# Start-up loads: order of the input and weight DMAs across the SP and Activation queues, and the semaphores that gate the first projections

A Trainium2 kernel in raw Bass, reviewed for correctness before it was run.

## The reference

~~~python
import numpy as np
import jax
import jax.numpy as jnp
def _softmax(x, axis=-1):
    return jax.nn.softmax(x, axis=axis)
def _gelu(x):
    return jax.nn.gelu(x, approximate=True)
def _silu(x):
    return jax.nn.silu(x)
def _sigmoid(x):
    return jax.nn.sigmoid(x)
def _layernorm(x, axis=-1, eps=1e-05):
    m = jnp.mean(x, axis=axis, keepdims=True)
    v = jnp.var(x, axis=axis, keepdims=True)
    return (x - m) / jnp.sqrt(v + eps)
def _scatter_add(tgt, idx, src, axis=0):
    return tgt.at[idx].add(src)
def _segment_sum(src, seg, n):
    return jax.ops.segment_sum(src, seg, n)
kernel_name = 'mk_prb_d1_jaxref_r8_c2dca7'
def setup_inputs(seed: int=0):
    np.random.seed(seed)
    _w = jnp.asarray
    def _L0_attn_setup():
        import math
        import jax, jax.numpy as jnp
        import numpy as np
        B, S, D, H = (1, 256, 256, 16)
        HD = D // H
        SCALE = HD ** (-0.5)
        EPS = 1e-05
        def _layernorm(y, w, b):
            mu = jnp.mean(y, -1, keepdims=True)
            var = jnp.mean((y - mu) ** 2, -1, keepdims=True)
            return (y - mu) * jax.lax.rsqrt(var + EPS) * w + b
        key = jax.random.key(seed)
        ks = jax.random.split(key, 8)
        std = D ** (-0.5)
        return {'x': jax.random.normal(ks[0], (B, S, D), jnp.float32), 'wq': jax.random.normal(ks[1], (D, D), jnp.float32) * std, 'wk': jax.random.normal(ks[2], (D, D), jnp.float32) * std, 'wv': jax.random.normal(ks[3], (D, D), jnp.float32) * std, 'wg': jax.random.normal(ks[4], (D, D), jnp.float32) * std, 'wo': jax.random.normal(ks[5], (D, D), jnp.float32) * std, 'ln_w': jnp.ones((D,), jnp.float32), 'ln_b': jnp.zeros((D,), jnp.float32)}
    _L0_attn_in = _L0_attn_setup()
    def _L0_ffn_setup():
        import jax, jax.numpy as jnp
        import numpy as np
        B, S, H = (1, 64, 256)
        I = 192
        E = 32
        K = 4
        SCALE = 1.8
        key = jax.random.key(seed)
        ks = jax.random.split(key, 9)
        init = lambda k, shape: jax.random.normal(k, shape, jnp.float32) * (1.0 / np.sqrt(shape[-1]))
        return {'x': jax.random.normal(ks[0], (B, S, H), jnp.float32), 'router_w': init(ks[1], (E, H)), 'router_b': jnp.zeros((E,), jnp.float32), 'gate_w': init(ks[2], (E, I, H)), 'up_w': init(ks[3], (E, I, H)), 'down_w': init(ks[4], (E, H, I)), 'shared_gate_w': init(ks[5], (I, H)), 'shared_up_w': init(ks[6], (I, H)), 'shared_down_w': init(ks[7], (H, I))}
    _L0_ffn_in = _L0_ffn_setup()
    _d = {'L0_attn_x': _L0_attn_in['x'], 'L0_attn_wq': _L0_attn_in['wq'], 'L0_attn_wk': _L0_attn_in['wk'], 'L0_attn_wv': _L0_attn_in['wv'], 'L0_attn_wg': _L0_attn_in['wg'], 'L0_attn_wo': _L0_attn_in['wo'], 'L0_attn_ln_w': _L0_attn_in['ln_w'], 'L0_attn_ln_b': _L0_attn_in['ln_b'], 'L0_ffn_router_w': _L0_ffn_in['router_w'], 'L0_ffn_router_b': _L0_ffn_in['router_b'], 'L0_ffn_gate_w': _L0_ffn_in['gate_w'], 'L0_ffn_up_w': _L0_ffn_in['up_w'], 'L0_ffn_down_w': _L0_ffn_in['down_w'], 'L0_ffn_shared_gate_w': _L0_ffn_in['shared_gate_w'], 'L0_ffn_shared_up_w': _L0_ffn_in['shared_up_w'], 'L0_ffn_shared_down_w': _L0_ffn_in['shared_down_w']}
    _x0 = _d['L0_attn_x']
    _d['L0_attn_x'] = jax.random.normal(jax.random.fold_in(jax.random.key(seed), 1), (2, 512, 256), dtype=_x0.dtype)
    del _x0
    return _d
def reference(L0_attn_x, L0_attn_wq, L0_attn_wk, L0_attn_wv, L0_attn_wg, L0_attn_wo, L0_attn_ln_w, L0_attn_ln_b, L0_ffn_router_w, L0_ffn_router_b, L0_ffn_gate_w, L0_ffn_up_w, L0_ffn_down_w, L0_ffn_shared_gate_w, L0_ffn_shared_up_w, L0_ffn_shared_down_w):
    def _L0_attn_ref(x, wq, wk, wv, wg, wo, ln_w, ln_b):
        import math
        import jax, jax.numpy as jnp
        import numpy as np
        B, S, D, H = (1, 256, 256, 16)
        HD = D // H
        SCALE = HD ** (-0.5)
        EPS = 1e-05
        def _layernorm(y, w, b):
            mu = jnp.mean(y, -1, keepdims=True)
            var = jnp.mean((y - mu) ** 2, -1, keepdims=True)
            return (y - mu) * jax.lax.rsqrt(var + EPS) * w + b
        bsz, seq_len, dim = x.shape
        def proj(w):
            return (x @ w.T).reshape(bsz, seq_len, H, HD).transpose(0, 2, 1, 3)
        q, k, v = (proj(wq), proj(wk), proj(wv))
        attn = jnp.einsum('bhid,bhjd->bhij', q, k) * SCALE
        gammas = 1.0 - jnp.exp(jnp.linspace(math.log(1 / 32), math.log(1 / 64), H)).astype(x.dtype)
        dist = jnp.arange(seq_len)[:, None] - jnp.arange(seq_len)[None, :]
        decay = gammas[:, None, None] ** jnp.abs(dist)[None]
        causal = (dist >= 0).astype(x.dtype)[None]
        scores = attn * (decay * causal)[None]
        y = jnp.einsum('bhij,bhjd->bhid', scores, v)
        y = y.transpose(0, 2, 1, 3).reshape(bsz, seq_len, dim)
        y = _layernorm(y, ln_w, ln_b)
        g = jax.nn.silu(x @ wg.T)
        return y * g @ wo.T
    def _L0_ffn_ref(x, router_w, router_b, gate_w, up_w, down_w, shared_gate_w, shared_up_w, shared_down_w):
        import jax, jax.numpy as jnp
        import numpy as np
        B, S, H = (1, 64, 256)
        I = 192
        E = 32
        K = 4
        SCALE = 1.8
        b, s, h = x.shape
        xf = x.reshape(-1, h).astype(jnp.float32)
        logits = xf @ router_w.T + router_b
        top_vals, top_idx = jax.lax.top_k(logits, K)
        rw = jax.nn.softmax(top_vals, axis=-1) * SCALE
        combine = jnp.einsum('tke,tk->te', jax.nn.one_hot(top_idx, E, dtype=xf.dtype), rw)
        g = jax.nn.silu(jnp.einsum('th,eih->tei', xf, gate_w))
        u = jnp.einsum('th,eih->tei', xf, up_w)
        routed = jnp.einsum('tei,ehi,te->th', g * u, down_w, combine)
        sg = jax.nn.silu(xf @ shared_gate_w.T)
        su = xf @ shared_up_w.T
        shared = sg * su @ shared_down_w.T
        return (routed + shared).reshape(b, s, h)
    x = L0_attn_x
    xn = _layernorm(x, axis=-1)
    x = x + _L0_attn_ref(xn, L0_attn_wq, L0_attn_wk, L0_attn_wv, L0_attn_wg, L0_attn_wo, L0_attn_ln_w, L0_attn_ln_b) + _L0_ffn_ref(xn, L0_ffn_router_w, L0_ffn_router_b, L0_ffn_gate_w, L0_ffn_up_w, L0_ffn_down_w, L0_ffn_shared_gate_w, L0_ffn_shared_up_w, L0_ffn_shared_down_w)
    return x
_drawn_inputs = setup_inputs
def setup_inputs(seed=0):
    import zlib
    import numpy as np
    out = dict(_drawn_inputs(seed))
    spreads = {'L0_attn_ln_w': (1.0, 0.2), 'L0_attn_ln_b': (0.0, 0.1), 'L0_ffn_router_b': (0.0, 0.1)}
    factors = {}
    for name, (base, spread) in spreads.items():
        noise = np.random.default_rng([zlib.crc32(name.encode()), seed]).standard_normal(out[name].shape)
        drawn = base * np.exp(spread * noise) if base else spread * noise
        out[name] = jnp.asarray(drawn.astype(out[name].dtype))
    for name, factor in factors.items():
        out[name] = (out[name] * factor).astype(out[name].dtype)
    return out
~~~

## The kernel before

This version passed the check below.

Parts that the change does not touch are left out, as marked.

~~~python
from contextlib import ExitStack
import numpy as np
import concourse.bass as bass
from concourse import mybir
F32 = mybir.dt.float32
BF16 = mybir.dt.bfloat16
U32 = mybir.dt.uint32
I32 = mybir.dt.int32
ALU = mybir.AluOpType
ACT = mybir.ActivationFunctionType
AX_X = mybir.AxisListType.X
P = 128
BATCH, SEQ, D = 2, 512, 256
TOK = BATCH * SEQ
NT = TOK // P
CPB = SEQ // P
KT = D // P
H, HD = 16, 16
HG = P // HD
SCALE = HD ** -0.5
EPS = 1e-5
E, TOPK, I = 32, 4, 192
I2 = I - P
RSCALE = 1.8
RSQRT_MAGIC = 0x5F3759DF
EW = KT * 2 * I + D
ROWS = TOK * TOPK
RING = 4
NB = -(-(E + (ROWS - 1) // P) // RING) * RING
FEWEST = E // RING
STRIDE = 4
LAST_MIXED = 4
MAXB = TOK // P
NA = NT * TOPK
LATE = 15
Q_FIRST = 2
Q_LATE = (LATE + 1) // RING
Q_END = NB // RING
T_RANK, T_INVERT, T_EXPERT = 1, 4, 5
DVE_PARTS, POOL_TILES = (((1, 0, D), (2, 0, D)), ((4, 0, D), (5, 0, D)), ((7, 0, D // 2), (7, D // 2, D))), (0, 3, 6)
TOTAL_ORDER = (1, 2, 0, 4, 5, 3, 6, 7)
WARM_UP = 16
LAG = 7
C_ID = 0
C_BM = C_ID + P
C_QD = C_BM + P
C_KD = C_QD + KT * P
C_GC = C_KD + H
C_PM = C_GC + KT
C_IO = C_PM + 2
C_PI = C_IO + P
C_FILL = C_PI + 1
C_TK = C_FILL + 1
C_LT = C_TK + NA
C_END = C_LT + P
# ... lines 56 to 83 left out
def build(nc, x, consts, decay, w_router, w_qkvg, w_out, w_sgu, w_sd1, w_sd2, lnwb, rbias, w_exp, w_exp2, xn_rows, y_rows, out):
    with ExitStack() as ctx:
        def sb(name, shape, dt=F32):
            return ctx.enter_context(nc.sbuf_tensor(name, shape, dt))
        def sem(name):
            return ctx.enter_context(nc.semaphore(name))
        w1 = sb("w1", [P, E * EW])
        w2 = sb("w2", [P, E * D])
        free1, free2 = [LATE * EW], [LATE * D]
        def early(*shape, dt=F32, of=w1, free=free1):
            n = int(np.prod(shape)) * mybir.dt.size(dt) // 4
            ap = of[:, free[0]:free[0] + n]
            free[0] += n
            assert free[0] <= of.shape[1]
            if dt != F32:
                ap = ap.bitcast(dt)
            if len(shape) == 2:
                ap = ap.rearrange("p (a b) -> p a b", a=shape[0])
            return ap
        x_sb = sb("x_sb", [P, NT, D])
        cst = sb("cst", [P, C_END])
        rw = sb("rw", [P, NA])
        codes = sb("codes", [P, NB + RING, 2], U32)
        eid_row = sb("eid_row", [1, NB + 1], I32)
        VG = HG * (P + HD)
        vz = early(KT * VG)
        xn = vz[:, 0:NT * D].rearrange("p (t d) -> p t d", t=NT)
        xnT = early(KT, TOK)
        dec = early(H * P)
        wqkvg = early(KT, 4 * D)
        st = early(H * P)
        wo = early(KT, D)
        wsgu = early(KT, 2 * I)
        wsd1 = early(D)
        lnw = early(D)
        lnb = early(D)
        wr = early(KT, E)
        rb = early(E)
        qk = early(2, 4 * P)
        qe = early(2, KT * P)
        qo = early(2, KT * P)
        qd = early(2, KT * P)
        v = early(2, D)
        wsd2 = sb("wsd2", [I2, D])
        stats = sb("stats", [P, NT, 6])
        mv = sb("mv", [P, NT, 2])
        rstd = sb("rstd", [P, NT])
        var = sb("var", [P, NT])
        newton = sb("newton", [P, NT])
        half_v = sb("half_v", [P, NT])
        gate = early(3, D)
        ktok = sb("ktok", [P, D])
        state_mem = sb("state_mem", [P, 2 * KT * P])
        state = state_mem[:, 0:KT * P]
        pmask = state_mem[:, KT * P:2 * KT * P]
        ystats = sb("ystats", [P, 6])
        ymv = sb("ymv", [P, 2])
        yrstd = sb("yrstd", [P, 1])
        yn = sb("yn", [P, 2, D])
        z1 = sb("z1", [P, D])
        z = early(2, D)
        sgs = sb("sgs", [P, I])
        hs = sb("hs", [P, 2, I])
        yT = sb("yT", [P, KT * P])
        zT = sb("zT", [P, KT * P])
        hT1 = sb("hT1", [P, P])
        hT2 = sb("hT2", [I2, P])
        logits = sb("logits", [P, NT, E])
        top = sb("top", [P, NT, 8])
        topi = sb("topi", [P, NT, 8], U32)
        topf = sb("topf", [P, NT, TOPK])
        ex = sb("ex", [P, NT, TOPK])
        exs = sb("exs", [P, NT])
        chosen = sb("chosen", [P, NA, E], BF16)
        mask = sb("mask", [P, NT, E], BF16)
        lt_bf = sb("lt_bf", [P, P], BF16)
        ones_bf = sb("ones_bf", [P, P], BF16)
        ranks = sb("ranks", [P, NT, E])
        counts = sb("counts", [P, E])
        over = sb("over", [P, E, MAXB - 1], BF16)
        nblk = sb("nblk", [P, E])
        ends = sb("ends", [P, E])
        ones_e = sb("ones_e", [P, E])
        base = sb("base", [P, E])
        slot_k = sb("slot_k", [P, NA])
        slot_i = sb("slot_i", [P, NA], U32)
        blk_i = sb("blk_i", [P, NA], U32)
        pos_i = sb("pos_i", [P, NA], U32)
        blk_f = sb("blk_f", [P, NA])
        pos_f = sb("pos_f", [P, NA])
        prod = early(NA, E, of=w2, free=free2)
        pos_hot = early(NA, P, dt=BF16, of=w2, free=free2)
        blk_hot = early(NA, NB, dt=BF16, of=w2, free=free2)
        loop_mem = sb("loop_mem", [P, RING * D + 2 * KT * P + 2 * I + 2 * NB])
        blk_code = loop_mem[:, 0:NA * NB].bitcast(BF16).rearrange("p (a b) -> p a b", a=NA)
        xg = sb("xg", [P, RING, D])
        xbT = sb("xbT", [P, 2, KT * P])
        eh = state_mem[:, 0:2 * I].rearrange("p (a b) -> p a b", a=2)
        gidx = sb("gidx", [P, RING], U32)
        sidx = sb("sidx", [P, RING], U32)
        ysb = loop_mem[:, 0:RING * D].rearrange("p (a b) -> p a b", a=RING)
        ehT = loop_mem[:, RING * D:RING * D + 2 * KT * P].rearrange("p (a b) -> p a b", a=2)
        sil = loop_mem[:, RING * D + 2 * KT * P:RING * D + 2 * KT * P + 2 * I].rearrange("p (a b) -> p a b", a=2)
        back = w1[:, 0:NA * D].rearrange("p (t k d) -> p t k d", t=NT, k=TOPK)
        inv = sb("inv", [P, 2 * NB])
        unused = sb("unused", [P, NB])
        code_f = sb("code_f", [P, NB])
        le = sb("le", [P, E])
        rounds_i = sb("rounds_i", [1, 1], I32)
        eid = sb("eid", [P, 1])
        bank = [ctx.enter_context(nc.psum_tensor(f"bank{i}", [P, 512], F32)) for i in range(8)]
        ps_tr, ps_qk, ps_vg, ps_sg, ps_s0, ps_s1, ps_y, ps_po = bank
        ps_s = [ps_s0, ps_s1]
        ps_xt, ps_gu, ps_eht, ps_dn = [ps_qk, ps_vg], [ps_sg, ps_s0], [ps_s1, ps_tr], [ps_po, ps_y]
        ident = cst[:, C_ID:C_ID + P]
        x_in = [sem(f"x_in{i}") for i in range(NT // 2)]
        c_in = sem("c_in")
        r_in = sem("r_in")
        w_in = sem("w_in")
        wqk_in = sem("wqk_in")
        wq_in = sem("wq_in")
        d_in = sem("d_in")
        dve_step = sem("dve_step")
        pool_seq = sem("pool_seq")
        xn_done = sem("xn_done")
        xnT_ps = sem("xnT_ps")
        xnT_sb = sem("xnT_sb")
        lg_ps = sem("lg_ps")
        lg_sb = sem("lg_sb")
        qk_ps = sem("qk_ps")
        qk_sb = sem("qk_sb")
        q_ready = sem("q_ready")
        vz_sb = sem("vz_sb")
        yt_sb = sem("yt_sb")
        yt_ps = sem("yt_ps")
        vg_ps = sem("vg_ps")
        vg_sb = sem("vg_sb")
        sg_ps = sem("sg_ps")
        sgs_sb = sem("sgs_sb")
        hs_sb = sem("hs_sb")
        sc_ps = sem("sc_ps")
        sc_sb = sem("sc_sb")
        kt_ps = sem("kt_ps")
        kt_sb = sem("kt_sb")
        pr_ps = sem("pr_ps")
        st_sb = sem("st_sb")
        y_ps = sem("y_ps")
        yn_sb = sem("yn_sb")
        z_sb = sem("z_sb")
        trb_ps = sem("trb_ps")
        trb_sb = sem("trb_sb")
        o_ps = sem("o_ps")
        res_sb = sem("res_sb")
        out_done = sem("out_done")
        xn_out = sem("xn_out")
        we_in = sem("we_in")
        wl_in = [sem(f"wl_in{i}") for i in range(2)]
        ones_sb = sem("ones_sb")
        pool_cst = sem("pool_cst")
        soft_in = sem("soft_in")
        soft_ex = sem("soft_ex")
        mask_sb = sem("mask_sb")
        rank_ps = sem("rank_ps")
        rank_sb = sem("rank_sb")
        hot_sb = sem("hot_sb")
        inv_ps = sem("inv_ps")
        inv_sb = sem("inv_sb")
        eid_ps = sem("eid_ps")
        eid_in = sem("eid_in")
        eid_sb = sem("eid_sb")
        gidx_sb = sem("gidx_sb")
        pool_go = sem("pool_go")
        tok_in = [sem(f"tok_in{i}") for i in range(RING)]
        xt_ps = sem("xt_ps")
        xt_sb = sem("xt_sb")
        gu_ps = sem("gu_ps")
        sil_sb = sem("sil_sb")
        eh_sb = sem("eh_sb")
        eht_ps = sem("eht_ps")
        eht_sb = sem("eht_sb")
        dn_ps = sem("dn_ps")
        ys_sb = sem("ys_sb")
        sent = [sem(f"sent{i}") for i in range(RING)]
        back_in = [sem(f"back_in{i}") for i in range(NT)]
        wtd_sb = sem("wtd_sb")
        tot_sb = [sem(f"tot_sb{i}") for i in range(NT)]
        block = ctx.enter_context(nc.Block())
        x_v = x.rearrange("b (t p) d -> p (b t) d", p=P)
        out_v = out.rearrange("b (t p) d -> p (b t) d", p=P)
        def states_before(t):
            return sum(1 for u in range(t) if u % CPB < CPB - 1)
        def need(eng, semaphore, value):
            if not isinstance(value, int) or value > 0:
                eng.wait_ge(semaphore, value)
        def filled_rounds(eng):
            eng.wait_ge(eid_sb, 1)
            return FEWEST + eng.value_load(eid_row[0:1, NB:NB + 1], min_val=0, max_val=Q_END - FEWEST)
        def expert_loop(eng, step, first, finish_first_phase, await_late=None):
            for i in range(first, RING * Q_FIRST):
                step(i // RING, i % RING, i)
                if i == LAST_MIXED:
                    finish_first_phase()
            with eng.Fori(Q_FIRST, Q_LATE) as q:
                for u in range(RING):
                    step(q, u, None)
            with eng.Fori(Q_LATE, FEWEST, 2) as q2:
                for q in (q2, q2 + 1):
                    if await_late:
                        await_late(q)
                    for u in range(RING):
                        step(q, u, None)
            rounds = filled_rounds(eng)
            for start in range(FEWEST, Q_END, STRIDE):
                with eng.If(rounds > start):
                    with eng.Fori(start, start + STRIDE) as q:
                        with eng.If(q < rounds):
                            for u in range(RING):
                                step(q, u, None)
            for u in range(3):
                step(rounds, u, NB + u)
        def live(i, stage):
            return i is None or 0 <= i - stage < NB
        @block.sync
        def _(sp):
            for u in range(NT // 2):
                if u == 2:
                    sp.dma_start(wqkvg[:, :, 0:2 * D], w_qkvg[:, :, 0:2 * D]).then_inc(wqk_in, 16)
                s = slice(2 * u, 2 * u + 2)
                sp.dma_start(x_sb[:, s, :], x_v[:, s, :]).then_inc(x_in[u], 16)
            sp.dma_start(wqkvg[:, :, 2 * D:4 * D], w_qkvg[:, :, 2 * D:4 * D]).then_inc(wq_in, 16)
            sp.dma_start(wsgu[:, :, :], w_sgu).then_inc(wq_in, 16)
            sp.dma_start(dec[:, :], decay).then_inc(d_in, 16)
            for half in range(2):
                s = slice(half * NT // 2, (half + 1) * NT // 2)
                sp.wait_ge(xn_done, (half + 1) * NT // 2)
                sp.dma_start(xn_rows.rearrange("(t p) d -> p t d", p=P)[:, s, :], xn[:, s, :]).then_inc(xn_out, 16)
            for e in range(0, LATE, 5):
                sp.dma_start(w1[:, e * EW:(e + 5) * EW], w_exp[:, e * EW:(e + 5) * EW]).then_inc(we_in, 16)
            sp.dma_start(w2[0:I2, 0:LATE * D], w_exp2[:, 0:LATE * D]).then_inc(we_in, 16)
            sp.wait_ge(xn_out, 32)
            sp.wait_ge(res_sb, NT)
            sp.dma_start(w2[0:I2, LATE * D:E * D], w_exp2[:, LATE * D:E * D]).then_inc(wl_in[0], 16)
            for n, e in enumerate(range(LATE, E), 1):
                if n >= 2:
                    sp.wait_ge(wl_in[n % 2], 16 * (n // 2))
                sp.dma_start(w1[:, e * EW:(e + 1) * EW], w_exp[:, e * EW:(e + 1) * EW]).then_inc(wl_in[n % 2], 16)
            rounds = filled_rounds(sp)
            for s in range(RING):
                sp.wait_ge(sent[s], 16 * rounds)
            y_v = y_rows.rearrange("(k t p) d -> t p k d", t=NT, p=P)
            for t in range(NT):
                sp.dma_start(back[:, t], y_v[t]).then_inc(back_in[t], 16)
            for t in TOTAL_ORDER:
                sp.wait_ge(tot_sb[t], sum(n == t for pair in DVE_PARTS for n, _, _ in pair) + (t in POOL_TILES))
                sp.dma_start(out_v[:, t, :], x_sb[:, t, :]).then_inc(out_done, 16)
            sp.wait_ge(out_done, 16 * NT)
        @block.scalar
        def _(act):
            act.dma_start(cst[:, :], consts).then_inc(c_in, 16)
            act.wait_ge(ones_sb, 1)
            nc.scalar.activation(sgs[:, 0:1], ones_bf[:, 0:1], ACT.Silu)
            act.dma_start(wr[:, :, :], w_router).then_inc(r_in, 16)
            act.dma_start(rb[:, :], rbias.partition_broadcast(P)).then_inc(r_in, 16)
            act.dma_start(wo[:, :, :], w_out).then_inc(w_in, 16)
            act.dma_start(wsd1[:, :], w_sd1).then_inc(w_in, 16)
            act.dma_start(wsd2[:, :], w_sd2).then_inc(w_in, 16)
            act.dma_start(lnw[:, :], lnwb[0].partition_broadcast(P)).then_inc(w_in, 16)
            act.dma_start(lnb[:, :], lnwb[1].partition_broadcast(P)).then_inc(w_in, 16)
            def take_features(u):
                act.wait_ge(xnT_ps, u + 1)
                nc.scalar.copy(xnT[:, :, 2 * u * P:2 * (u + 1) * P],
                               ps_s[u % 2][:, :].rearrange("p (g n) -> p g n", g=KT)).then_inc(xnT_sb, 1)
            def take_projections(t):
                act.wait_ge(qk_ps, t + 1)
                nc.scalar.copy(qk[:, t % 2, :], ps_qk[:, :]).then_inc(qk_sb, 1)
                act.wait_ge(vg_ps, t + 1)
                nc.scalar.copy(v[:, t % 2, :], ps_vg[:, 0:D]).then_inc(vg_sb, 1)
                nc.scalar.activation(gate[:, t % 3, :], ps_vg[:, D:2 * D], ACT.Silu).then_inc(vg_sb, 1)
            def take_shared_gate(t):
                act.wait_ge(sg_ps, t + 1)
                nc.scalar.activation(sgs[:, :], ps_sg[:, 0:I], ACT.Silu).then_inc(sgs_sb, 1)
            def take_transposed(t):
                act.wait_ge(trb_ps, t + 1)
                nc.scalar.copy(hT1[:, :], ps_tr[:, 0:P]).then_inc(trb_sb, 1)
                nc.scalar.copy(hT2[:, :], ps_tr[0:I2, P:2 * P]).then_inc(trb_sb, 1)
                nc.scalar.copy(zT[:, :], ps_tr[:, 2 * P:4 * P]).then_inc(trb_sb, 1)
            def take_outputs(t):
                act.wait_ge(y_ps, t + 1)
                nc.scalar.copy(yT[:, :], ps_y[:, 0:D]).then_inc(yt_sb, 1)
            def step(q, u, i):
                n = RING * q + u
                if live(i, 0):
                    need(act, xt_ps, n + 1)
                    need(act, gu_ps, n - 1)
                    nc.scalar.copy(xbT[:, u % 2, :], ps_xt[u % 2][:, 0:KT * P]).then_inc(xt_sb, 1)
                if live(i, 1):
                    need(act, gu_ps, n)
                    need(act, eh_sb, n - 2)
                    nc.scalar.activation(sil[:, (u - 1) % 2, :], ps_gu[(u - 1) % 2][:, 0:I], ACT.Silu).then_inc(sil_sb, 1)
                if live(i, 2):
                    need(act, eht_ps, n - 1)
                    need(act, dn_ps, n - 3)
                    nc.scalar.copy(ehT[:, u % 2, :], ps_eht[u % 2][:, 0:KT * P]).then_inc(eht_sb, 1)
            take_features(0)
            take_projections(0)
            take_shared_gate(0)
            for u in range(1, NT // 2):
                take_features(u)
            for t in range(NT):
                if t + 1 < NT:
                    take_projections(t + 1)
                if t == NT - 1:
                    step(0, 0, 0)
                    step(0, 1, 1)
                if t >= 1:
                    take_transposed(t - 1)
                if t + 1 < NT:
                    take_shared_gate(t + 1)
                if t == 0:
                    act.wait_ge(soft_in, 1)
                    nc.scalar.activation(ex[:, :, :], ex[:, :, :], ACT.Exp).then_inc(soft_ex, 1)
                take_outputs(t)
            expert_loop(act, step, 2, lambda: take_transposed(NT - 1))
            for n in POOL_TILES:
                act.wait_ge(back_in[n], 16)
                for k in range(TOPK):
                    a = n * TOPK + k
                    nc.scalar.activation(back[:, n, k, :], back[:, n, k, :], ACT.Copy,
                                         scale=rw[:, a:a + 1]).then_inc(wtd_sb, 1)
        @block.gpsimd
        def _(pool):
            steps = [0]
            def step(ins):
                steps[0] += 1
                ins.then_inc(pool_seq, 1)
                pool.wait_ge(pool_seq, steps[0])
            def mask_queries(t):
                pool.wait_ge(qk_sb, t + 1)
                if t == 0:
                    pool.wait_ge(c_in, 16)
                q = qk[:, t % 2, 0:KT * P]
                nc.gpsimd.tensor_scalar(qe[:, t % 2, :], q, cst[:, C_PM:C_PM + 1], None, ALU.mult).then_inc(q_ready, 1)
                nc.gpsimd.tensor_scalar(qo[:, t % 2, :], q, cst[:, C_PM + 1:C_PM + 2], None, ALU.mult).then_inc(q_ready, 1)
                nc.gpsimd.tensor_tensor(qd[:, t % 2, :], q, cst[:, C_QD:C_QD + KT * P], ALU.mult).then_inc(q_ready, 1)
            def gate_output(t):
                pool.wait_ge(yn_sb, t + 1)
                if t == 0:
                    pool.wait_ge(w_in, 80)
                step(nc.gpsimd.tensor_tensor(z1[:, :], yn[:, t % 2, :], lnw[:, :], ALU.mult))
                step(nc.gpsimd.tensor_tensor(z1[:, :], z1[:, :], lnb[:, :], ALU.add))
                pool.wait_ge(vg_sb, 2 * (t + 1))
                nc.gpsimd.tensor_tensor(z[:, t % 2, :], z1[:, :], gate[:, t % 3, :], ALU.mult).then_inc(z_sb, 1)
            def pool_step(q, u, j):
                n = RING * q + u
                if live(j, 0):
                    need(pool, gidx_sb, n + 1)
                    pool.sem_inc(pool_go, 1)
                    need(pool, xt_ps, n - RING + 1)
                    pool.sem_inc(pool_go, 1)
                    nc.gpsimd.indirect_dma_start(
                        xg[:, u, :], None, xn_rows, bass.IndirectOffsetOnAxis(ap=gidx[:, u:u + 1], axis=0),
                    ).then_inc(tok_in[u], 16)
                if live(j, LAG):
                    w = (u - LAG) % RING
                    need(pool, ys_sb, n - LAG + 1)
                    pool.sem_inc(pool_go, 1)
                    nc.gpsimd.indirect_dma_start(
                        y_rows, bass.IndirectOffsetOnAxis(ap=sidx[:, w:w + 1], axis=0), ysb[:, w, :], None,
                        bounds_check=ROWS - 1, oob_is_err=False,
                    ).then_inc(sent[w], 16)
            def spread_values(t):
                pool.wait_ge(vg_sb, 2 * (t + 1))
                if t >= 1:
                    pool.wait_ge(y_ps, t)
                nc.gpsimd.tensor_copy(vz[:, :].rearrange("p (h c) -> p h c", c=P + HD)[:, :, 0:HD],
                                      v[:, t % 2, :].rearrange("p (h d) -> p h d", d=HD)).then_inc(vz_sb, 1)
            nc.gpsimd.memset(ones_bf[:, :], 1.0).then_inc(ones_sb, 1)
            pool.wait_ge(c_in, 16)
            nc.gpsimd.memset(ones_e[:, :], 1.0)
            nc.gpsimd.tensor_copy(lt_bf[:, :], cst[:, C_LT:C_LT + P]).then_inc(pool_cst, 1)
# ... lines 464 to 758 left out
        def _(pe):
# ... lines 760 to 806 left out
            def project_qk(t, between=lambda m: None):
                if t >= 1:
                    pe.wait_ge(qk_sb, t)
                for m in range(2 * KT):
                    between(m)
                    for g in range(KT):
                        last = nc.tensor.matmul(ps_qk[:, m * P:(m + 1) * P], wqkvg[:, g, m * P:(m + 1) * P],
                                                tokens(g, t), start=(g == 0), stop=(g == KT - 1))
                last.then_inc(qk_ps, 1)
            def project_vg(t):
                if t >= 1:
                    pe.wait_ge(vg_sb, 2 * t)
                for g in range(KT):
                    last = nc.tensor.matmul(ps_vg[:, :], tokens(g, t), wqkvg[:, g, 2 * D:4 * D],
                                            start=(g == 0), stop=(g == KT - 1))
                last.then_inc(vg_ps, 1)
            def project_shared(t):
                if t >= 1:
                    pe.wait_ge(hs_sb, t)
                for g in range(KT):
                    last = nc.tensor.matmul(ps_sg[:, 0:2 * I], tokens(g, t), wsgu[:, g, :],
                                            start=(g == 0), stop=(g == KT - 1))
                last.then_inc(sg_ps, 1)
# ... lines 830 to 869 left out
                for g in range(KT):
                    last = nc.tensor.matmul(ps_y[:, g * P:(g + 1) * P], state[:, g * P:(g + 1) * P],
                                            qd[:, t % 2, g * P:(g + 1) * P], start=(g == 0), stop=False, skip_group_check=True)
                if t % CPB < CPB - 1:
                    last.then_inc(pr_ps, 1)
            def chunk_products(t):
                pe.wait_ge(kt_sb, states_before(t) + 1)
                pe.wait_ge(vg_sb, 2 * (t + 1))
                if t == 0:
                    pe.wait_ge(lg_sb, 1)
                if t >= 2:
                    pe.wait_ge(res_sb, t - 1)
                for g in range(KT):
                    last = nc.tensor.matmul(ps_po[:, g * P:(g + 1) * P], ktok[:, g * P:(g + 1) * P],
                                            v[:, t % 2, g * P:(g + 1) * P], start=True, stop=True)
                if t % CPB == 0:
                    last.then_inc(pr_ps, 1)
            def weigh_values(t, r):
                pe.wait_ge(sc_sb, 4 * t + r + 1)
                if r == 0:
                    pe.wait_ge(vz_sb, t + 1)
                for s in range(4 * r, 4 * r + 4):
                    g, h = divmod(head_of_slot(s), HG)
                    last = nc.tensor.matmul(ps_y[:, g * P:(g + 1) * P], vz[:, g * VG + h * P:g * VG + (h + 1) * P],
                                            st[:, s * P:(s + 1) * P],
                                            start=(s == 0 and t % CPB == 0), stop=(s == H - 1), skip_group_check=True)
                if r == 3:
                    last.then_inc(y_ps, 1)
            def transpose_outputs(t):
                pe.wait_ge(yt_sb, t + 1)
                for g in range(KT):
                    last = nc.tensor.transpose(ps_y[:, D + g * P:D + (g + 1) * P], yT[:, g * P:(g + 1) * P], ident)
                last.then_inc(yt_ps, 1)
            def transpose_back(t):
                pe.wait_ge(hs_sb, t + 1)
                pe.wait_ge(z_sb, t + 1)
                nc.tensor.transpose(ps_tr[:, 0:P], hs[:, t % 2, 0:P], ident)
                nc.tensor.transpose(ps_tr[0:I2, P:2 * P], hs[:, t % 2, P:I], ident)
                for g in range(KT):
                    last = nc.tensor.transpose(ps_tr[:, (2 + g) * P:(3 + g) * P], z[:, t % 2, g * P:(g + 1) * P], ident)
                last.then_inc(trb_ps, 1)
            def project_out(t):
                pe.wait_ge(trb_sb, 3 * t + 1)
                if t == 0:
                    pe.wait_ge(w_in, 80)
                pe.wait_ge(st_sb, states_before(min(t + 2, NT)))
                if t >= 1:
                    pe.wait_ge(res_sb, t)
                o = ps_po[:, D:2 * D]
                nc.tensor.matmul(o, hT1[:, :], wsd1[:, :], start=True, stop=False)
                pe.wait_ge(trb_sb, 3 * t + 2)
                nc.tensor.matmul(o, hT2[:, :], wsd2[:, :], start=False, stop=False)
                pe.wait_ge(trb_sb, 3 * t + 3)
                for g in range(KT):
                    last = nc.tensor.matmul(o, zT[:, g * P:(g + 1) * P], wo[:, g, :], start=False, stop=(g == KT - 1))
                last.then_inc(o_ps, 1)
            def finish_first_phase():
                pe.wait_ge(eht_sb, LAST_MIXED - 2)
                transpose_back(NT - 1)
                pe.wait_ge(ys_sb, 1)
                project_out(NT - 1)
            def step(q, u, i):
                n = RING * q + u
                if live(i, 1):
                    e_gu = expert(n - 1)
                if live(i, 3):
                    e_dn = expert(n - 3)
                if live(i, 0):
                    need(pe, tok_in[u], 16 * (q + 1))
                    need(pe, xt_sb, n - 1)
                    for g in range(KT):
                        last = nc.tensor.transpose(ps_xt[u % 2][:, g * P:(g + 1) * P], xg[:, u, g * P:(g + 1) * P], ident)
                    last.then_inc(xt_ps, 1)
                if live(i, 1):
                    if i == 1:
                        pe.wait_ge(we_in, 16 * (LATE // 5 + 1))
                    need(pe, xt_sb, n)
                    need(pe, eh_sb, n - 2)
                    for g in range(KT):
                        last = nc.tensor.matmul(ps_gu[(u - 1) % 2][:, 0:2 * I], xbT[:, (u - 1) % 2, g * P:(g + 1) * P],
                                                w1[:, bass.ds(e_gu * EW + g * 2 * I, 2 * I)],
                                                start=(g == 0), stop=(g == KT - 1))
                    last.then_inc(gu_ps, 1)
                if live(i, 2):
                    need(pe, eh_sb, n - 1)
                    need(pe, eht_sb, n - 3)
                    for g, f in enumerate((0, I2)):
                        last = nc.tensor.transpose(ps_eht[u % 2][:, g * P:(g + 1) * P], eh[:, u % 2, f:f + P], ident)
                    last.then_inc(eht_ps, 1)
                if live(i, 3):
                    need(pe, eht_sb, n - 2)
                    need(pe, ys_sb, n - 4)
                    if i == 3:
                        pe.wait_ge(res_sb, NT - 1)
                    if i == 4:
                        pe.wait_ge(yn_sb, NT)
                    if i == LAST_MIXED + 1:
                        pe.wait_ge(res_sb, NT)
                    nc.tensor.matmul(ps_dn[(u - 3) % 2][:, 0:D], ehT[:, (u - 3) % 2, P:2 * P],
                                     w1[:, bass.ds(e_dn * EW + KT * 2 * I, D)], start=True, stop=False)
                    nc.tensor.matmul(ps_dn[(u - 3) % 2][:, 0:D], ehT[0:I2, (u - 3) % 2, 0:P],
                                     w2[0:I2, bass.ds(e_dn * D, D)], start=False, stop=True).then_inc(dn_ps, 1)
            def expert(b):
                return pe.value_load(eid_row[0:1, bass.ds(b, 1)], min_val=0, max_val=E - 1)
            def await_late(q):
                for late in wl_in:
                    pe.wait_ge(late, 16 * (RING // 2 * (q + 1) - (LATE - 1) // 2))
            transpose_tokens(0)
            warm_up(WARM_UP // 4)
            pe.wait_ge(xnT_sb, 1)
            pe.wait_ge(wqk_in, 16)
            project_qk(0)
            pe.wait_ge(wq_in, 32)
            project_vg(0)
            project_shared(0)
            for u in range(1, NT // 2):
                transpose_tokens(u)
            def some_logits(m):
                for t in range(m * NT // 4, (m + 1) * NT // 4):
                    router_logits(t)
            project_qk(1, some_logits)
            for t in range(NT):
                more = t + 1 < NT
                scores(t, 0)
                if t >= 1:
                    transpose_outputs(t - 1)
                if t % CPB < CPB - 1:
                    transpose_keys(t)
                if t == 0:
                    project_vg(1)
                elif more:
                    project_qk(t + 1)
                else:
                    pe.wait_ge(vg_sb, 2 * NT)
                    pe.wait_ge(hs_sb, NT)
                    step(0, 0, 0)
                    step(0, 1, 1)
                scores(t, 1)
                if t >= 1 and more:
                    project_vg(t + 1)
                route(t)
                if t % CPB < CPB - 1:
                    chunk_products(t)
                from_state(t)
                weigh_values(t, 0)
                weigh_values(t, 1)
                if t >= 1:
                    if t % CPB < CPB - 1:
                        pe.wait_ge(kt_sb, states_before(t) + 1)
                    transpose_back(t - 1)
                if more:
                    project_shared(t + 1)
                weigh_values(t, 2)
                weigh_values(t, 3)
                if t >= 1:
                    project_out(t - 1)
            transpose_outputs(NT - 1)
            expert_loop(pe, step, 2, finish_first_phase, await_late)
def expert_weights(a):
    gu = np.concatenate([a["ffn_gate_w"], a["ffn_up_w"]], axis=1).transpose(2, 0, 1)
    gu = gu.reshape(KT, P, E, 2 * I).transpose(1, 2, 0, 3).reshape(P, E, KT * 2 * I)
    down = a["ffn_down_w"][:, :, I2:].transpose(2, 0, 1)
    return np.ascontiguousarray(np.concatenate([gu, down], axis=2)).reshape(P, E * EW)
def kernel(**inp):
    import concourse.bacc as bacc
    from concourse.bass_utils import run_bass_kernel_spmd
    a = {k[3:]: np.asarray(v) for k, v in inp.items()}
    def by_rows(w):
        return np.ascontiguousarray(w.reshape(-1, P, w.shape[1]).transpose(1, 0, 2))
    consts, decay = constants()
    arrays = {
        "x": a["attn_x"],
        "consts": consts,
        "decay": decay,
        "w_router": by_rows(a["ffn_router_w"].T),
        "w_qkvg": by_rows(np.concatenate([a["attn_w" + n].T for n in "qkvg"], axis=1)),
        "w_out": by_rows(a["attn_wo"].T),
        "w_sgu": by_rows(np.concatenate([a["ffn_shared_gate_w"].T, a["ffn_shared_up_w"].T], axis=1)),
        "w_sd1": np.ascontiguousarray(a["ffn_shared_down_w"].T[:P]),
        "w_sd2": np.ascontiguousarray(a["ffn_shared_down_w"].T[P:]),
        "lnwb": np.stack([a["attn_ln_w"], a["attn_ln_b"]]),
        "rbias": a["ffn_router_b"],
        "w_exp": expert_weights(a),
        "w_exp2": np.ascontiguousarray(a["ffn_down_w"][:, :, :I2].transpose(2, 0, 1)).reshape(I2, E * D),
    }
    nc = bacc.Bacc("TRN2", target_bir_lowering=False, num_devices=1)
    args = [nc.dram_tensor(n + "_dram", v.shape, F32, kind="ExternalInput").ap() for n, v in arrays.items()]
    out = nc.dram_tensor("out_dram", (BATCH, SEQ, D), F32, kind="ExternalOutput").ap()
    xn_rows = nc.dram_tensor("xn_rows", (TOK, D), F32, kind="Internal").ap()
    y_rows = nc.dram_tensor("y_rows", (ROWS, D), F32, kind="Internal").ap()
    build(nc, *args, xn_rows, y_rows, out)
    r = run_bass_kernel_spmd(nc, [{n + "_dram": v for n, v in arrays.items()}], core_ids=[0])
    return r.results[0]["out_dram"]
~~~

## The change

The start-up path is rearranged so that all four slices of x are requested before any projection weight, which lets the layer norm and the token transposes begin as early as possible. The value/gate weights and the shared-expert weights get their own semaphores, so `project_vg(0)` no longer waits for `wsgu`. The output, shared-down and layer-norm loads move from the Activation queue to the end of SP's initial batch, so that the Activation engine reaches its compute sooner and these late-needed tensors do not compete with the early ones.

~~~diff
--- before.py
+++ after.py
@@ -200,9 +200,10 @@
         c_in = sem("c_in")
         r_in = sem("r_in")
         w_in = sem("w_in")
         wqk_in = sem("wqk_in")
-        wq_in = sem("wq_in")
+        wvg_in = sem("wvg_in")
+        wsg_in = sem("wsg_in")
         d_in = sem("d_in")
         dve_step = sem("dve_step")
         pool_seq = sem("pool_seq")
         xn_done = sem("xn_done")
@@ -305,15 +306,19 @@
             return i is None or 0 <= i - stage < NB
         @block.sync
         def _(sp):
             for u in range(NT // 2):
-                if u == 2:
-                    sp.dma_start(wqkvg[:, :, 0:2 * D], w_qkvg[:, :, 0:2 * D]).then_inc(wqk_in, 16)
                 s = slice(2 * u, 2 * u + 2)
                 sp.dma_start(x_sb[:, s, :], x_v[:, s, :]).then_inc(x_in[u], 16)
-            sp.dma_start(wqkvg[:, :, 2 * D:4 * D], w_qkvg[:, :, 2 * D:4 * D]).then_inc(wq_in, 16)
-            sp.dma_start(wsgu[:, :, :], w_sgu).then_inc(wq_in, 16)
+            sp.dma_start(wqkvg[:, :, 0:2 * D], w_qkvg[:, :, 0:2 * D]).then_inc(wqk_in, 16)
+            sp.dma_start(wqkvg[:, :, 2 * D:4 * D], w_qkvg[:, :, 2 * D:4 * D]).then_inc(wvg_in, 16)
+            sp.dma_start(wsgu[:, :, :], w_sgu).then_inc(wsg_in, 16)
             sp.dma_start(dec[:, :], decay).then_inc(d_in, 16)
+            sp.dma_start(wo[:, :, :], w_out).then_inc(w_in, 16)
+            sp.dma_start(wsd1[:, :], w_sd1).then_inc(w_in, 16)
+            sp.dma_start(wsd2[:, :], w_sd2).then_inc(w_in, 16)
+            sp.dma_start(lnw[:, :], lnwb[0].partition_broadcast(P)).then_inc(w_in, 16)
+            sp.dma_start(lnb[:, :], lnwb[1].partition_broadcast(P)).then_inc(w_in, 16)
             for half in range(2):
                 s = slice(half * NT // 2, (half + 1) * NT // 2)
                 sp.wait_ge(xn_done, (half + 1) * NT // 2)
                 sp.dma_start(xn_rows.rearrange("(t p) d -> p t d", p=P)[:, s, :], xn[:, s, :]).then_inc(xn_out, 16)
@@ -343,13 +348,8 @@
             act.wait_ge(ones_sb, 1)
             nc.scalar.activation(sgs[:, 0:1], ones_bf[:, 0:1], ACT.Silu)
             act.dma_start(wr[:, :, :], w_router).then_inc(r_in, 16)
             act.dma_start(rb[:, :], rbias.partition_broadcast(P)).then_inc(r_in, 16)
-            act.dma_start(wo[:, :, :], w_out).then_inc(w_in, 16)
-            act.dma_start(wsd1[:, :], w_sd1).then_inc(w_in, 16)
-            act.dma_start(wsd2[:, :], w_sd2).then_inc(w_in, 16)
-            act.dma_start(lnw[:, :], lnwb[0].partition_broadcast(P)).then_inc(w_in, 16)
-            act.dma_start(lnb[:, :], lnwb[1].partition_broadcast(P)).then_inc(w_in, 16)
             def take_features(u):
                 act.wait_ge(xnT_ps, u + 1)
                 nc.scalar.copy(xnT[:, :, 2 * u * P:2 * (u + 1) * P],
                                ps_s[u % 2][:, :].rearrange("p (g n) -> p g n", g=KT)).then_inc(xnT_sb, 1)
@@ -978,10 +978,11 @@
             warm_up(WARM_UP // 4)
             pe.wait_ge(xnT_sb, 1)
             pe.wait_ge(wqk_in, 16)
             project_qk(0)
-            pe.wait_ge(wq_in, 32)
+            pe.wait_ge(wvg_in, 16)
             project_vg(0)
+            pe.wait_ge(wsg_in, 16)
             project_shared(0)
             for u in range(1, NT // 2):
                 transpose_tokens(u)
             def some_logits(m):
~~~

## The check

The check is the build for the chip, then a run in the instruction-level simulator with its race detector on. The run must end, and the outputs must be finite and agree with the reference within bounds. The ways it can end:

A. it passes
B. a data race: two accesses to the same memory (SBUF, PSUM or DRAM) that nothing orders, a PSUM bank conflict among them
C. a semaphore race: a wait that different increments can meet, or an increment or clear that is not ordered with a wait and can change what the wait sees
D. deadlock or hang: instructions wait on each other for ever, whether the build finds the cycle, the simulator stops, or the run times out
E. NaN or inf turns up in an output or on the way
F. wrong values: finite, but they differ from the reference by more than the check allows
G. a read of memory that was never written or still holds another tile's data, or an access out of bounds
H. the build refuses the kernel: no space, an operand or instruction that the hardware rules do not allow, or a check of the builder such as low-precision accumulation
I. the chip stops the program with an error

## The review, before the run

**Split of `wq_in`.** The old wait of 32 covered two DMAs.
- `wvg_in` now has one producer, the load of `wqkvg[:, :, 2 * D:4 * D]`, which adds 16. PE waits for 16 directly before `project_vg(0)`.
- `wsg_in` has one producer, the load of `wsgu`, also 16. PE waits for 16 directly before `project_shared(0)`.
- Each wait equals the full count of a single DMA, so no partial sum can satisfy it. The Trainium skill's DMA page says that only the full count means that all the data has landed.
- Later trips (`project_vg(1)`, `project_shared(t + 1)`) follow on PE in program order and need no new wait.
- In the shown code only PE reads these weights. `warm_up` runs before any of these waits, as it did before.

**`wqk_in`.** It still has one DMA and one wait of 16, ahead of `project_qk(0)`. That load writes columns 0:512 of each group and the next writes 512:1024, so the two DMAs do not overlap. Placing it after the fourth x slice changes only arrival time.

**`w_in`.** Five loads (`wo`, `wsd1`, `wsd2`, `lnw`, `lnb`) add 5 × 16 = 80. The five Activation copies are removed, so the total stays 80. Pool waits for 80 in `gate_output(0)` and PE waits for 80 in `project_out(0)`. Both waits need all five, so completion order within the queue does not matter.

**`r_in`, `c_in`.** Their loads remain on Activation with unchanged counts. No shown wait relies on Activation having issued the moved loads.

**Deadlock.** SP issues 4 + 3 + 1 + 5 = 13 loads with no wait between them, then blocks on `xn_done`. That semaphore depends on x and the layer norm, and all x loads are already issued. Nothing SP issues after that block is needed to reach `xn_done`. The five moved loads are ahead of it, so Pool and PE cannot be starved of `w_in`.

**Reuse of the early area.**
- `wo`, `wsgu`, `wsd1`, `lnw` and `lnb` live in `w1` from column 15 × 1024 on, where SP later loads experts 15 to 31.
- Those loads follow `sp.wait_ge(res_sb, NT)`. The last residual follows `project_out(NT - 1)`, which follows PE's `w_in`, `wvg_in` and `wsg_in` waits and Pool's `z_sb`.
- Both the old DMA writes and the reads are therefore ordered before the overwrite. Moving the issuer to SP does not weaken this, because the order comes from the semaphores.
- `wsd2` has its own buffer.

**Early area size.** The allocations are unchanged. They sum to about 16,992 of the 17,408 floats available.

**Expert weights.** The early expert loads write columns below `LATE * EW`, disjoint from the moved destinations. `we_in` still reaches 4 × 16 = 64, which matches PE's wait. `wl_in` is untouched.

**Legality.** The moved transfers are plain fp32 copies or partition broadcasts, and SP and Activation both use hardware descriptor generation. One extra semaphore brings the count to roughly one hundred of the 256 on the core, of which some are reserved. The new names do not collide with others.

**PSUM and numerics.** No matmul, bank, flag or arithmetic changes. PE's order of instructions is the same apart from the split wait.

**Least trusted place.** The stores of `xn` to `xn_rows` now stand behind five more loads on SP's queue, so they may finish later. `xn` shares memory with `vz`, which Pool fills, and Pool gathers from `xn_rows`. The waits on `xn_out` that must guard those accesses are in lines not shown. If they exist, as a race-checked earlier version implies, the delay is harmless. If an ordering rested only on timing, the delay might not be harmless on a chip.

A second, smaller doubt is a leftover `wq_in` in the omitted lines, which would stop the build. Only PE needs that data and its one visible wait is replaced.

Chances: A 94%, B 2%, C 1%, D 1%, E 0.3%, F 0.4%, G 0.5%, H 0.7%, I 0.1%.

Forecast: A.

## The result

The version passed the check.

## Which parts matter

Each of these was run through the same check:

- the change without its part at lines 347 to 351 (from `act.dma_start(wo[:, :, :], w_out).then_inc(w_in, 16)`) of the kernel before: failed with a data race ("RaceCondition: Single-core race (core 0) / WRITE(w1) without proper synchronization with prior op WRITE(w1) that updates w_in to 16, but this WRITE only waited on w_in >= 0. Both are SDMA packets (numbered per (queue, engine) ring, over the whole run, in the order their producers registered them): prior is packets on HWDGE queue of Activation (qActDynamicHW) engines 0,1,2,3,4,5,6,7,8,9,10,11,12,13,14,15 (#3 on engine 0); current is packets on HWDGE queue of SP (qSPDynamicHW) engines 0,1,2,3,4,5,6,7,8,9,10,11,12,13,14,15 (#8 on engine 0): different DMA qu")

## Why

The change moves loads between queues and splits one semaphore. It holds because every moved destination still has one start-up load, and each shown wait on `w_in`, `wqk_in`, `wvg_in` and `wsg_in` names the full count of the loads it covers.

**Five moved loads: one writer.** `wo`, `wsd1`, `wsd2`, `lnw` and `lnb` are now issued only by SP. The run that kept the Activation copies failed with "WRITE(w1) without proper synchronization with prior op WRITE(w1) that updates w_in to 16, but this WRITE only waited on w_in >= 0". Both queues then wrote the same bytes, and SP waits on nothing between its initial loads. The message names packet #3 on Activation and #8 on SP. Counting from zero, with one packet per load on that ring, Activation's #3 follows `cst`, `wr` and `rb`. SP's #8 follows four x slices, two `wqkvg` halves, `wsgu` and `dec`. Both are the load of `wo`. So the deletion is needed, not tidying.

**`w_in` count.** Five loads give 5 × 16 = 80, and `pe.wait_ge(w_in, 80)` and `pool.wait_ge(w_in, 80)` ask for all of it. With both copies present ten loads would give 160, and 80 could be met by a mixture. That follows from the count; the run reported the write against write.

**`wvg_in` and `wsg_in`.** Each has one load of 16 and one wait of 16, placed directly before `project_vg(0)` and `project_shared(0)`. Keeping one semaphore with waits of 16 and then 32 would have been a natural slip. Increments from `wsgu` could then help meet the first wait while the value/gate half was still landing. Not run.

**`wqk_in`.** One load and one wait of 16 remain. The two `wqkvg` loads write columns 0 to 511 and 512 to 1023 of each group, so they do not overlap.

**SP's order.** Thirteen loads are issued before `sp.wait_ge(xn_done, (half + 1) * NT // 2)`, with no wait among them. All four x slices and all five `w_in` loads come before that block. Had the five been placed after the later `sp.wait_ge(res_sb, NT)`, SP would stand at that wait with `w_in` at 0. Pool would stand at its wait of 80 in `gate_output(0)`, so `z_sb` would stay at 0. PE could not pass `transpose_back(0)`, which comes before `project_out(0)`, and could never produce the outputs that `res_sb` counts. That would be a deadlock. Not run.

**Reuse of `w1`.** `wo` occupies columns 25856 to 26367, inside expert 25's slice, and `lnb` starts expert 27's. SP overwrites them only after `sp.wait_ge(res_sb, NT)`. Before its last `project_out`, PE has waited on `w_in` in `project_out(0)` and on `z_sb` in `transpose_back`, which Pool raises after reading `lnw` and `lnb`.

**Not settled.** Only the deletion was tested by leaving it out. The runs do not show whether the semaphore split or the later place of the query/key load matters for correctness or speed. The guards on `xn_rows` and on the memory shared by `xn` and `vz` lie in lines left out above. The pass shows that the check found no fault there, not what the guards are.

## On a chip

The pass says nothing of whether start-up became faster on a chip; no timing is shown. The page "DMA: Bandwidth & Descriptors" says loads issued from SP and Activation run on the same 16 engines, so moving them changes issue time and arrival order rather than adding bandwidth. Correctness rests on waits for full counts, which that page gives as the sign that data has landed, but no chip run is shown.

## The review in hindsight

The forecast was right. The deciding step was "The five Activation copies are removed, so the total stays 80", taken together with the check that each new semaphore has one producer of 16 and one wait of 16. The first of these names exactly the part whose absence made the other run fail.

One small gap is real. The review treated the removal only as a matter of the `w_in` total. It did not say that two live copies would also be two unordered writes to the same columns of `w1`, which is what the tool reported. The lines showed it: SP's thirteen initial loads have no wait between them, and Activation's copies had none on SP either.

The place it trusted least, the later `xn_out`, rested on lines left out above, and it said so. The pass is consistent with its reading there but does not display the guard.

## What to carry to other kernels

When a load moves from one DMA queue to another, check that the old issue is gone. Two queues writing the same bytes without a wait are a race even when the data is identical, as the run with both copies showed.

Recount every semaphore that the moved loads raise, and check that each wait can be met only by the full counts of the loads that it covers. When one wait over several loads that are in flight together becomes several waits, give each load its own semaphore, because a smaller count on a shared one then does not tell which load has landed.
